# A change to a kernel

A Trainium2 kernel in Tile for eight cores. Each change is traced through the code before it is run; then its result is given, and at the end why.

## The inputs

From the reference program:

~~~python
kernel_name = 'mk_seq_postln_d2_jaxref_r4_bee1ac'
~~~

The reference program's inputs, by name, type and shape, before any split over the cores:

~~~text
L0_attn_x: bfloat16 [4, 1024, 512]
L0_attn_wq: bfloat16 [512, 512]
L0_attn_wk: bfloat16 [512, 512]
L0_attn_wv: bfloat16 [512, 512]
L0_attn_wo: bfloat16 [512, 512]
L0_attn_bo: bfloat16 [512]
L0_ffn_W1: bfloat16 [2048, 512]
L0_ffn_b1: bfloat16 [2048]
L0_ffn_W2: bfloat16 [512, 2048]
L0_ffn_b2: bfloat16 [512]
L1_attn_Wq: bfloat16 [512, 512]
L1_attn_bq: bfloat16 [512]
L1_attn_Wk: bfloat16 [512, 512]
L1_attn_bk: bfloat16 [512]
L1_attn_Wv: bfloat16 [512, 512]
L1_attn_bv: bfloat16 [512]
L1_attn_Wo: bfloat16 [512, 512]
L1_attn_bo: bfloat16 [512]
L1_ffn_W0: bfloat16 [2048, 512]
L1_ffn_bias0: bfloat16 [2048]
L1_ffn_W1: bfloat16 [512, 2048]
L1_ffn_bias1: bfloat16 [512]
~~~

## The kernel

This version passes the check below.

~~~python
import math
import numpy as np
from concourse import mybir, bass
from concourse.libnrt import get_dma_mask_from_physical, PhysicalAddress, logical_to_physical_core_id
F32 = mybir.dt.float32
BF = mybir.dt.bfloat16
FP16 = mybir.dt.float16
ALU = mybir.AluOpType
AF = mybir.ActivationFunctionType
AX = mybir.AxisListType
GROUPS = [list(range(8))]
ALL8 = ("core_a", "core_b", "hbm")
def input_shard_spec():
    return {
        "L0_attn_x": (("core_a", "core_b"), None, None),
        "L0_attn_wq": (None, "hbm"),
        "L0_attn_wk": (None, "hbm"),
        "L0_attn_wv": (None, "hbm"),
        "L0_ffn_W1": (ALL8, None),
        "L0_ffn_W2": (None, ALL8),
        "L1_attn_Wq": (ALL8, None),
        "L1_attn_Wk": (ALL8, None),
        "L1_attn_Wv": (ALL8, None),
        "L1_attn_Wo": (ALL8, None),
        "L1_ffn_W0": (ALL8, None),
        "L1_ffn_W1": (None, ALL8),
    }
class Peers:
    def __init__(self, tc):
        self.tc = tc
    def arms(self):
        return self.tc.SwitchCoreId([mybir.EngineType.Pool], n=128)
    @staticmethod
    def target(arm, rank):
        d = logical_to_physical_core_id(
            arm.logical - arm.logical % 8 + rank, arm.node_id_4, trn_type="TRN2")
        mask = get_dma_mask_from_physical(int(arm) % 128, d)
        return PhysicalAddress.from_phys(d), mask
    @staticmethod
    def incoming(arm, ranks):
        n = 0
        base = arm.logical - arm.logical % 8
        for r in ranks:
            s = logical_to_physical_core_id(base + r, arm.node_id_4, trn_type="TRN2")
            d = logical_to_physical_core_id(arm.logical, arm.node_id_4, trn_type="TRN2")
            n += bin(get_dma_mask_from_physical(s, d)).count("1")
        return n
def kernel(tc, ins, outs):
    nc = tc.nc
    out = outs[0]
    pid = nc.partition_id()
    half = pid % 2
    PE, ACT, DVE, POOL, SP = nc.tensor, nc.scalar, nc.vector, nc.gpsimd, nc.sync
    SCALE = 1.0 / math.sqrt(32.0)
    MAGIC = 12582912.0
    peers = Peers(tc)
    decay = np.exp(-np.arange(1024, dtype=np.float64) / 1024.0)
    dk = decay.reshape(2, 2, 2, 128).transpose(1, 3, 0, 2).reshape(2, 128, 4)
    dec_dram = nc.inline_tensor(
        np.ascontiguousarray(np.concatenate([dk, 1e-6 / dk], axis=2).astype(np.float32)), name="decay_tab")
    eye = np.eye(128, dtype=np.float32)
    bf = mybir.dt.np(BF)
    eyeb_dram = nc.inline_tensor(eye.astype(bf), name="eyeb_tab")
    cm = np.where(np.arange(128)[:, None] <= np.arange(128)[None, :], 3.0e38, 0.0)
    cm_dram = nc.inline_tensor(cm.astype(bf), name="cmask_tab")
    bm = np.zeros((128, 132), dtype=np.float32)
    for j in range(4):
        bm[j * 32:(j + 1) * 32, j * 32:(j + 1) * 32] = 1.0
        bm[j * 32:(j + 1) * 32, 128 + j] = 1.0
    f32_dram = nc.inline_tensor(np.ascontiguousarray(np.concatenate([eye, bm, bm], axis=1)), name="f32_tab")
    with tc.sbuf_pool(name="const", bufs=1) as cst, \
         tc.sbuf_pool(name="wts", bufs=1) as wp, \
         tc.manual_schedule(engines={mybir.EngineType.PE, mybir.EngineType.Activation, mybir.EngineType.DVE}):
        at_cm = tc.sbuf_pool(name="attn", bufs=1)
        at = at_cm.__enter__()
        pool = {}
        ps_cm = tc.psum_pool(name="ps1", bufs=1)
        pool["p"] = ps_cm.__enter__()
        bufs = {"s": 3, "a": 1, "m": 1}
        def psS(shape, dt, name):
            return pool["p"].tile(shape, dt, tag="s", bufs=bufs["s"], name=name)
        def psA(shape, dt, name):
            return pool["p"].tile(shape, dt, tag="a", bufs=bufs["a"], name=name)
        def psM(shape, dt, name):
            return pool["p"].tile(shape, dt, tag="m", bufs=bufs["m"], name=name)
        xin = at.tile([128, 8, 512], BF, name="xin")
        xd = ins["L0_attn_x"]
        def load_x(eng, t0, n):
            eng.dma_start(out=xin[:, t0:t0 + n, :],
                          in_=xd[0, t0 * 128:(t0 + n) * 128, :].rearrange("(t p) d -> p t d", p=128))
        wq = at.tile([128, 4, 256], BF, name="wq")
        wk = at.tile([128, 4, 256], BF, name="wk")
        wv = at.tile([128, 4, 256], BF, name="wv")
        w1n = at.tile([128, 2, 512], BF, name="w1n")
        w2n = at.tile([128, 4, 256], BF, name="w2n")
        qkn = wp.tile([128, 512], BF, name="qkn")
        von = wp.tile([128, 512], BF, name="von")
        f0n = wp.tile([128, 2, 512], BF, name="f0n")
        f1n = wp.tile([128, 4, 256], BF, name="f1n")
        identb = cst.tile([128, 128], BF, name="identb")
        cmask = cst.tile([128, 128], BF, name="cmask")
        f32t = cst.tile([128, 392], F32, name="f32t")
        identf = f32t[:, 0:128]
        bmask = f32t[:, 128:392].rearrange("p (a b) -> p a b", a=2)
        def load_c(eng, tl, nm):
            eng.dma_start(out=tl[:], in_=ins[nm][:, :].rearrange("(c p) d -> p c d", p=128))
        load_x(SP, 0, 2)
        ACT.dma_start(out=identb[:], in_=eyeb_dram[:, :])
        load_c(ACT, wk, "L0_attn_wk")
        load_c(SP, wq, "L0_attn_wq")
        load_c(ACT, w1n, "L0_ffn_W1")
        load_x(SP, 2, 2)
        load_c(ACT, w2n, "L0_ffn_W2")
        load_c(SP, wv, "L0_attn_wv")
        SP.dma_start(out=cmask[:], in_=cm_dram[:, :])
        SP.dma_start(out=f32t[:], in_=f32_dram[:, :])
        load_x(SP, 4, 2)
        load_x(SP, 6, 2)
        SP.dma_start(out=qkn[0:64, :], in_=ins["L1_attn_Wq"][:, :])
        SP.dma_start(out=qkn[64:128, :], in_=ins["L1_attn_Wk"][:, :])
        SP.dma_start(out=von[0:64, :], in_=ins["L1_attn_Wv"][:, :])
        SP.dma_start(out=von[64:128, :], in_=ins["L1_attn_Wo"][:, :])
        load_c(SP, f0n, "L1_ffn_W0")
        load_c(SP, f1n, "L1_ffn_W1")
        bst = cst.tile([36, 128], BF, name="bstage")
        SP.dma_start(out=bst[0:16, :], in_=ins["L0_ffn_b1"][:].rearrange("(c p) -> c p", p=128))
        SP.dma_start(out=bst[16:32, :], in_=ins["L1_ffn_bias0"][:].rearrange("(c p) -> c p", p=128))
        SP.dma_start(out=bst[32:36, :], in_=ins["L1_attn_bq"][:].rearrange("(c p) -> c p", p=128))
        wo = wp.tile([128, 4, 512], BF, name="wo")
        wod = ins["L0_attn_wo"]
        SP.dma_start(out=wo[:, 0:2, :], in_=wod[bass.ds(half * 256, 256), :].rearrange("(c p) d -> p c d", p=128))
        SP.dma_start(out=wo[:, 2:4, :], in_=wod[bass.ds(256 - half * 256, 256), :].rearrange("(c p) d -> p c d", p=128))
        xown = wp.tile([128, 4, 512], BF, name="xown")
        for q in range(2):
            SP.dma_start(out=xown[:, 2 * q:2 * q + 2, :],
                         in_=xd[0, bass.ds(half * 256 + q * 512, 256), :].rearrange("(t p) d -> p t d", p=128))
        brow = cst.tile([1, 5, 512], BF, name="brow")
        for i, nm in enumerate(("L0_attn_bo", "L1_attn_bk", "L1_attn_bv", "L1_attn_bo", "L1_ffn_bias1")):
            SP.dma_start(out=brow[:, i, :], in_=ins[nm][None, :])
        b2bc = cst.tile([128, 512], BF, name="b2bc")
        SP.dma_start(out=b2bc[:], in_=ins["L0_ffn_b2"][:].partition_broadcast(128))
        dtab = cst.tile([128, 8], F32, name="dtab")
        SP.dma_start(out=dtab[:], in_=dec_dram[bass.ds(half, 1), :, :].rearrange("o p c -> (o p) c"))
        ACT.preload_act_table_set("natural_log_exp_and_others")
        ones = cst.tile([128, 512], BF, name="ones")
        DVE.memset(ones[:], 1.0)
        zeros = cst.tile([1, 32], BF, name="zeros")
        DVE.memset(zeros[:], 0.0)
        onesf = cst.tile([128, 128], F32, name="onesf")
        DVE.memset(onesf[:], 1.0)
        epsc = cst.tile([128, 3], F32, name="epsc")
        DVE.memset(epsc[:, 0:1], 1e-5)
        DVE.memset(epsc[:, 1:2], MAGIC)
        DVE.memset(epsc[:, 2:3], -0.5)
        def warm(n):
            pw = psA([128, 512], F32, "warm")
            for _ in range(n):
                PE.matmul(pw[:], lhsT=ones[:, 0:128], rhs=ones[:], start=True, stop=True)
        warm(7)
        xT = at.tile([128, 4, 1024], BF, name="xT")
        KQ = at.tile([128, 2, 2, 1024], BF, name="KQ")
        V = at.tile([128, 8, 256], BF, name="V")
        def make_xT(ch, eng):
            pt = psM([128, 4, 2, 128], BF, "xtp")
            for t in range(2):
                for c in range(4):
                    PE.transpose(pt[:, c, t, :], xin[:, 2 * ch + t, c * 128:(c + 1) * 128], identb[:])
            eng(xT[:, :, ch * 256:(ch + 1) * 256], pt[:].rearrange("p c t w -> p c (t w)"))
        def proj_KQ(g, ch, eng):
            ps = psM([128, 2, 256], F32, "projT")
            for k, w in ((0, wk), (1, wq)):
                for c in range(4):
                    PE.matmul(ps[:, k, :], lhsT=w[:, c, g * 128:(g + 1) * 128],
                              rhs=xT[:, c, ch * 256:(ch + 1) * 256], start=(c == 0), stop=(c == 3))
            eng(KQ[:, g, :, ch * 256:(ch + 1) * 256], ps[:])
        def proj_V(ch, eng):
            ps = psM([128, 2, 256], F32, "projV")
            for t in range(2):
                for c in range(4):
                    PE.matmul(ps[:, t, :], lhsT=xT[:, c, (2 * ch + t) * 128:(2 * ch + t + 1) * 128],
                              rhs=wv[:, c, :], start=(c == 0), stop=(c == 3))
            eng(V[:, 2 * ch:2 * ch + 2, :], ps[:])
        def gather(dst, src, stream):
            with tc.collective(replica_groups=GROUPS, stream=stream, shared_outs=[dst[:]], sems=1) as cc:
                inc = cc.remote_dma_broadcast_einops(dst[:], src[:], remote_sem=cc.sems[0], repeat="R p f -> S p R f")
                cc.wait_inc(cc.sems[0], inc, acquire=[dst[:]])
        am = cst.tile([128, 2], F32, name="am")
        amx = cst.tile([1, 2], F32, name="amx")
        amg = cst.tile([1, 8, 2], F32, name="amg")
        dl = cst.tile([1, 4], F32, name="dl")
        dlb = cst.tile([128, 4], F32, name="dlb")
        sh1 = wp.tile([128, 2048], BF, name="sh1")
        sh2 = wp.tile([128, 1024], BF, name="sh2")
        sh3 = wp.tile([128, 2048], BF, name="sh3")
        WF = wp.tile([128, 8, 2048], BF, name="WF")
        WA = wp.tile([128, 8, 1024], BF, name="WA")
        WG = wp.tile([128, 8, 2048], BF, name="WG")
        T = [at.tile([128, 1024], BF, name="T%d" % i) for i in range(2)]
        wflat = [w1n[:].rearrange("p a b -> p (a b)"), w2n[:].rearrange("p a b -> p (a b)")]
        cp = cst.tile([128, 4], F32, name="cp")
        cnts = cst.tile([1, 4], F32, name="cnts")
        cng = cst.tile([1, 8, 4], F32, name="cng")
        al = cst.tile([1, 4], F32, name="al")
        aln = cst.tile([1, 2, 2], F32, name="aln")
        alb = cst.tile([128, 4], F32, name="alb")
        bcolf = cst.tile([128, 36], F32, name="bcolf")
        def absmax(i):
            DVE.tensor_reduce(am[:, i:i + 1], wflat[i], axis=AX.X, op=ALU.max, apply_absolute_value=True)
        def absmax_send():
            pam = psM([1, 2, 128], F32, "pam")
            for i in range(2):
                PE.transpose(pam[:, i, :], am[:, i:i + 1], identf)
            DVE.tensor_reduce(amx[:], pam[:], axis=AX.X, op=ALU.max)
            gather(amg, amx, "amax")
        def thresholds():
            DVE.tensor_reduce(dl[:, 0:2], amg[:].rearrange("p r k -> p k r"), axis=AX.X, op=ALU.max)
            DVE.tensor_scalar(dl[:, 2:4], dl[:, 0:2], -0.05, None, op0=ALU.mult)
            DVE.tensor_scalar(dl[:, 0:2], dl[:, 0:2], 0.05, None, op0=ALU.mult)
            pdl = psM([128, 4], F32, "pdl")
            PE.matmul(pdl[:], lhsT=onesf[0:1, :], rhs=dl[:], start=True, stop=True)
            DVE.tensor_copy(dlb[:], pdl[:])
        def ternarize(i):
            A = at.tile([128, 1024], BF, name="mA")
            B = at.tile([128, 1024], BF, name="mB")
            DVE.tensor_scalar(A[:], wflat[i], dlb[:, i:i + 1], None, op0=ALU.is_gt)
            DVE.tensor_scalar(B[:], wflat[i], dlb[:, 2 + i:3 + i], None, op0=ALU.is_lt)
            DVE.tensor_tensor(T[i][:], A[:], B[:], op=ALU.subtract)
        def trans_block(dst_aps, src_aps, eng=None):
            pt = psM([128, len(src_aps), 128], BF, "wtp")
            for j, s in enumerate(src_aps):
                PE.transpose(pt[:, j, :], s, identb[:])
            (eng or DVE.tensor_copy)(dst_aps, pt[:])
        def wf1():
            trans_block(sh1[:, 0:1024].rearrange("p (c k) -> p c k", c=8),
                        [T[0][:, h * 512 + c * 128:h * 512 + (c + 1) * 128] for c in range(4) for h in range(2)])
        def wf2():
            trans_block(sh1[:, 1024:2048].rearrange("p (h k) -> p h k", h=8),
                        [T[1][:, o * 256 + h * 128:o * 256 + (h + 1) * 128] for h in range(2) for o in range(4)])
            gather(WF, sh1, "wf")
        s2 = sh2[:].rearrange("p (c m) -> p c m", c=4)
        def wa1():
            trans_block(s2[:, :, 0:128], [qkn[:, c * 128:(c + 1) * 128] for c in range(4)])
        def wa2():
            trans_block(s2[:, :, 128:256], [von[:, c * 128:(c + 1) * 128] for c in range(4)])
            gather(WA, sh2, "wa")
        def wg():
            trans_block(sh3[:, 0:1024].rearrange("p (c k) -> p c k", c=8),
                        [f0n[:, h, c * 128:(c + 1) * 128] for c in range(4) for h in range(2)], ACT.copy)
            trans_block(sh3[:, 1024:2048].rearrange("p (c k) -> p c k", c=8),
                        [f1n[:, o, h * 128:(h + 1) * 128] for h in range(2) for o in range(4)], ACT.copy)
            gather(WG, sh3, "wg")
        def count(i):
            P = at.tile([128, 1024], BF, name="mP")
            DVE.tensor_tensor_reduce(P[:], T[i][:], wflat[i], 1.0, 0.0, ALU.mult, ALU.add, cp[:, 2 * i:2 * i + 1])
            DVE.tensor_tensor_reduce(P[:], T[i][:], T[i][:], 1.0, 0.0, ALU.mult, ALU.add, cp[:, 2 * i + 1:2 * i + 2])
        def count_send():
            pc = psM([1, 4], F32, "pcnt")
            PE.matmul(pc[:], lhsT=onesf[:, 0:1], rhs=cp[:], start=True, stop=True)
            DVE.tensor_copy(cnts[:], pc[:])
            gather(cng, cnts, "cnt")
        def alphas():
            DVE.tensor_reduce(al[:], cng[:].rearrange("p r k -> p k r"), axis=AX.X, op=ALU.add)
            alv = al[:].rearrange("p (i k) -> p i k", k=2)
            DVE.tensor_scalar(aln[:, :, 1:2], alv[:, :, 1:2], 1.0, None, op0=ALU.max)
            DVE.reciprocal(aln[:, :, 1:2], aln[:, :, 1:2])
            DVE.tensor_tensor(aln[:, :, 0:1], alv[:, :, 0:1], aln[:, :, 1:2], op=ALU.mult)
            pal = psM([128, 4], F32, "pal")
            PE.matmul(pal[:], lhsT=onesf[0:1, :], rhs=aln[:].rearrange("p i k -> p (i k)"), start=True, stop=True)
            DVE.tensor_copy(alb[:], pal[:])
            pbc = psM([128, 36], BF, "pbc")
            PE.transpose(pbc[:], bst[:], identb[0:36, 0:36])
            DVE.tensor_copy(bcolf[:], pbc[:])
        x1 = wp.tile([128, 4, 512], FP16, name="x1")
        x1T = wp.tile([128, 4, 512], FP16, name="x1T")
        lnp = wp
        lnst = {}
        def ln_bn(src, k):
            st6 = lnp.tile([128, 6], F32, name="bst6", bufs=4)
            DVE.bn_stats(st6[:], src)
            mv = lnp.tile([128, 2], F32, name="bmv", bufs=4)
            DVE.bn_aggr(mv[:], st6[:])
            lnst[k] = [mv, lnp.tile([128, 1], F32, name="brs", bufs=4)]
        def ln_rs(k, how):
            mv, rs = lnst[k]
            if how == "lnexp":
                ACT.activation(rs[:], mv[:, 1:2], AF.Ln, bias=epsc[:, 0:1])
                ACT.activation(rs[:], rs[:], AF.Exp, scale=-0.5)
            elif how == "rsqrt":
                ACT.activation(rs[:], mv[:, 1:2], AF.Abs_reciprocal_sqrt, bias=epsc[:, 0:1])
            else:
                POOL.tensor_scalar(rs[:], mv[:, 1:2], 1e-5, None, op0=ALU.add)
                POOL.tensor_tensor(rs[:], rs[:], epsc[:, 2:3], op=ALU.pow)
        def ln_ap(dst, src, k):
            mv, rs = lnst[k]
            DVE.tensor_scalar(dst, src, mv[:, 0:1], rs[:], op0=ALU.subtract, op1=ALU.mult)
        def ln_all(dst, src, k, how):
            ln_bn(src, k)
            ln_rs(k, how)
            ln_ap(dst, src, k)
        def transp(dst, src, ident, dt, t, eng):
            pt = psM([128, 4, 128], dt, "trp")
            for c in range(4):
                PE.transpose(pt[:, c, :], src[:, c * 128:(c + 1) * 128], ident[:])
            eng(dst[:, :, t * 128:(t + 1) * 128], pt[:])
        identh = cst.tile([128, 128], FP16, name="identh")
        ctx = at.tile([128, 4, 2, 256], BF, name="ctx")
        cx = wp.tile([128, 2, 4, 256], BF, name="cx")
        def exchange_ctx(qh):
            with tc.collective(replica_groups=GROUPS, stream="ctx%d" % qh, shared_outs=[cx[:, qh, 2:4, :]], sems=1) as cc:
                for arm in peers.arms():
                    me = arm.logical % 8
                    pa, mask = peers.target(arm, me ^ 1)
                    cc.remote_dma(cx[:, qh, 2:4, :], ctx[:, 2 * qh + 1 - me % 2, :, :], remote_sem=cc.sems[0],
                                  pid=pa.pnc, routing_id=pa.rid, dma_engine_mask=mask)
                    cc.wait_inc(cc.sems[0], peers.incoming(arm, [me ^ 1]), acquire=[cx[:, qh, 2:4, :]])
            DVE.tensor_copy(cx[:, qh, 0:2, :].rearrange("p g w -> p (g w)"),
                            ctx[:, bass.ds(half + 2 * qh, 1), :, :].rearrange("p o g w -> p (o g w)"))
        wops = {}
        def wo_mm(t):
            q, w = t // 2, t % 2
            ps = wops[t] = psM([128, 512], F32, "wops")
            PE.matmul(ps[:], lhsT=ones[0:1, 0:128], rhs=brow[:, 0, :], start=True, stop=False)
            PE.matmul(ps[:], lhsT=identb[:], rhs=xown[:, t, :], start=False, stop=False)
            for c in range(4):
                PE.matmul(ps[:], lhsT=cx[:, q, c, w * 128:(w + 1) * 128], rhs=wo[:, c, :], start=False, stop=(c == 3))
        def wo_out(t):
            z = at.tile([128, 512], F32, name="zS", bufs=2)
            DVE.tensor_copy(z[:], wops[t][:])
            wops[t] = z
            ln_bn(z[:], t)
        steps = [(g, qc, kp) for g in range(2) for qc in range(4) for kp in range(qc + 1)]
        Pt = {}
        def scores(i):
            g, qc, kp = steps[i]
            diag = kp == qc
            wid = 384 if diag else 512
            for hp in range(2):
                st = psS([128, 2, 512], F32, "st")
                for k in range(2):
                    off = 128 if diag and k else 0
                    for hh in range(2):
                        r = (hp * 2 + hh) * 32
                        PE.matmul(st[:, hh, k * 256:k * 256 + 256 - off],
                                  lhsT=KQ[r:r + 32, g, 0, (2 * kp + k) * 128:(2 * kp + k + 1) * 128],
                                  rhs=KQ[r:r + 32, g, 1, qc * 256 + off:(qc + 1) * 256],
                                  start=True, stop=True, tile_position=(r, 0))
                P = at.tile([128, 2, 512], BF, name="P", bufs=6)
                ACT.activation(P[:, :, 0:wid], st[:, :, 0:wid], AF.Exp, scale=SCALE)
                Pt[i, hp] = P
        def causal(i):
            g, qc, kp = steps[i]
            if kp == qc:
                for hp in range(2):
                    Pv = Pt[i, hp][:].rearrange("p h (k w) -> p h k w", k=2)[:, :, :, 0:128]
                    DVE.tensor_tensor(Pv, Pv, cmask[:, None, None, :].to_broadcast([128, 2, 2, 128]), op=ALU.min)
        cur = {}
        def values(i):
            g, qc, kp = steps[i]
            diag = kp == qc
            if kp == 0:
                cur["acc"] = psA([128, 2, 256], F32, "acc")
                for h in range(4):
                    PE.matmul(cur["acc"][h * 32:(h + 1) * 32].rearrange("p a b -> p (a b)"), lhsT=zeros[0:1, :],
                              rhs=ones[0:1, :], start=True, stop=False, tile_position=(0, h * 32))
            acc = cur["acc"]
            for w in range(2):
                for k in range(2):
                    off = 128 if diag and k else 0
                    for h in range(4):
                        PE.matmul(acc[h * 32:(h + 1) * 32, w, off:256],
                                  lhsT=ones[:, 0:32] if w else V[:, 2 * kp + k, g * 128 + h * 32:g * 128 + (h + 1) * 32],
                                  rhs=Pt[i, h // 2][:, h % 2, k * 256:k * 256 + 256 - off],
                                  start=False, stop=(diag and k == 1 and w == 1), tile_position=(0, h * 32))
            if not diag:
                return None
            src = acc
            if i + 1 < len(steps):
                src = at.tile([128, 2, 256], F32, name="accS", bufs=2)
                DVE.tensor_copy(src[:], acc[:])
            rec = at.tile([128, 256], F32, name="rec", bufs=2)
            ACT.activation(rec[:], src[:, 1, :], AF.Ln)
            ACT.activation(rec[:], rec[:], AF.Exp, scale=-1.0)
            def finish():
                DVE.tensor_tensor(ctx[:, qc, g, :], src[:, 0, :], rec[:], op=ALU.mult)
            return finish
        dcopy, acopy = DVE.tensor_copy, ACT.copy
        def warmM(n):
            pw = psM([128, 512], F32, "warmM")
            for _ in range(n):
                PE.matmul(pw[:], lhsT=ones[:, 0:128], rhs=ones[:], start=True, stop=True)
        pre = {
            0: [lambda: proj_V(0, dcopy), lambda: make_xT(1, acopy), lambda: proj_KQ(0, 1, dcopy)],
            2: [lambda: make_xT(2, dcopy), lambda: proj_KQ(0, 2, dcopy)],
            5: [lambda: proj_KQ(0, 3, dcopy)],
        }
        fill = {
            0: [lambda: absmax(0)],
            1: [lambda: proj_V(1, dcopy), lambda: absmax(1)],
            2: [absmax_send],
            3: [lambda: proj_V(2, dcopy)],
            4: [lambda: make_xT(3, dcopy), thresholds],
            5: [lambda: ternarize(0)],
            6: [lambda: proj_V(3, dcopy), lambda: ternarize(1)],
            7: [wf1, lambda: warmM(1)],
            8: [wf2, lambda: warmM(1)],
            90: [lambda: proj_KQ(1, 0, dcopy)],
            9: [lambda: proj_KQ(1, 1, dcopy)], 10: [lambda: count(0)],
            11: [lambda: proj_KQ(1, 2, dcopy), lambda: count(1)], 12: [count_send],
            13: [lambda: dcopy(identh[:], identb[:]), lambda: warmM(1)],
            14: [lambda: exchange_ctx(0), lambda: proj_KQ(1, 3, dcopy)],
            15: [wa1, lambda: warmM(1)],
            16: [wa2, lambda: warmM(1)],
            17: [lambda: wo_mm(0), lambda: wo_out(0)],
            18: [lambda: ln_rs(0, "lnexp"), lambda: wo_mm(1), lambda: wo_out(1), lambda: ln_ap(x1[:, 0, :], wops[0][:], 0)],
            19: [lambda: ln_rs(1, "lnexp"), lambda: transp(x1T, x1[:, 0, :], identh, FP16, 0, dcopy),
                 lambda: ln_ap(x1[:, 1, :], wops[1][:], 1)],
        }
        pre[9] = fill.pop(90)
        make_xT(0, acopy)
        proj_KQ(0, 0, acopy)
        scores(0)
        causal(0)
        fin_ = None
        for i in range(len(steps)):
            last = i + 1 == len(steps)
            for f in pre.get(i, ()):
                f()
            if not last:
                scores(i + 1)
            for f in fill.get(i, ()):
                f()
            if fin_:
                fin_()
            fin_ = values(i)
            if not last:
                causal(i + 1)
        fin_()
        exchange_ctx(1)
        transp(x1T, x1[:, 1, :], identh, FP16, 1, dcopy)
        alphas()
        at_cm.__exit__(None, None, None)
        ps_cm.__exit__(None, None, None)
        ps_cm = tc.psum_pool(name="ps2", bufs=1, reuse_waits="tile")
        pool["p"] = ps_cm.__enter__()
        bufs.update({"s": 2, "a": 2, "m": 2})
        lt_cm = tc.sbuf_pool(name="late", bufs=1, reuse_waits="tile")
        wk_ = lt_cm.__enter__()
        def xr(name, dt):
            return wk_.tile([128, 4, 512], dt, name=name)
        def xt(name, dt):
            return wk_.tile([128, 4, 512], dt, name=name, tag="xt", bufs=2)
        WF1 = WF[:, :, 0:1024].rearrange("p r (c h) -> p r c h", c=4)
        WF2 = WF[:, :, 1024:2048].rearrange("p r (h o) -> p r h o", h=2)
        hT = wk_.tile([128, 16, 512], FP16, name="hT")
        def ffn1(xTt, W1v, bias0, scale, hf, r2):
            ps = psS([128, 4, 256], F32, "f1ps")
            for k in range(4):
                for c in range(4):
                    PE.matmul(ps[:, k, :], lhsT=W1v[:, r2 * 2 + k // 2, c, (k % 2) * 128:(k % 2 + 1) * 128],
                              rhs=xTt[:, c, hf * 256:(hf + 1) * 256], start=(c == 0), stop=(c == 3))
            for k in range(4):
                i = r2 * 4 + k
                ACT.activation(hT[:, i, hf * 256:(hf + 1) * 256], ps[:, k, :], AF.Gelu,
                               bias=bcolf[:, bias0 + i:bias0 + i + 1], scale=scale)
        ACT.preload_act_table(AF.Gelu)
        a1 = alb[:, 0:1]
        ffn1(x1T, WF1, 0, a1, 0, 0)
        wo_mm(2)
        ffn1(x1T, WF1, 0, a1, 0, 1)
        wo_mm(3)
        ln_all(x1[:, 2, :], wops[2][:], 2, "pool")
        ffn1(x1T, WF1, 0, a1, 0, 2)
        ln_all(x1[:, 3, :], wops[3][:], 3, "pool")
        transp(x1T, x1[:, 2, :], identh, FP16, 2, dcopy)
        ffn1(x1T, WF1, 0, a1, 0, 3)
        transp(x1T, x1[:, 3, :], identh, FP16, 3, dcopy)
        for r2 in range(4):
            ffn1(x1T, WF1, 0, a1, 1, r2)
        ACT.preload_act_table(AF.Abs_reciprocal_sqrt)
        y = wk_.tile([128, 4, 512], F32, name="y")
        ym = cst.tile([128, 4], F32, name="ym")
        for t in range(4):
            ps = psA([128, 512], F32, "f2ps")
            for i in range(16):
                PE.matmul(ps[:], lhsT=hT[:, i, t * 128:(t + 1) * 128], rhs=WF2[:, i // 2, i % 2, :],
                          start=(i == 0), stop=(i == 15))
            DVE.scalar_tensor_tensor(y[:, t, :], ps[:], alb[:, 2:3], b2bc[:], op0=ALU.mult, op1=ALU.add)
            DVE.tensor_reduce(ym[:, t:t + 1], y[:, t, :], axis=AX.X, op=ALU.max, apply_absolute_value=True)
        ym1 = cst.tile([128, 1], F32, name="ym1")
        DVE.tensor_reduce(ym1[:], ym[:], axis=AX.X, op=ALU.max)
        pym = psM([1, 128], F32, "pym")
        warm(2)
        PE.transpose(pym[:], ym1[:], identf)
        yx = cst.tile([1, 1], F32, name="yx")
        DVE.tensor_reduce(yx[:], pym[:], axis=AX.X, op=ALU.max)
        yg = cst.tile([1, 8, 1], F32, name="yg")
        gather(yg, yx, "ymax")
        wg()
        zps = {}
        def z_x1(t):
            zps[t] = psA([128, 512], F32, "zps")
            PE.matmul(zps[t][:], lhsT=identh[:], rhs=x1[:, t, :], start=True, stop=False)
        def warmS(n):
            pw = psS([128, 512], F32, "warmS")
            for _ in range(n):
                PE.matmul(pw[:], lhsT=ones[:, 0:128], rhs=ones[:], start=True, stop=True)
        z_x1(0)
        z_x1(1)
        warmS(4)
        pys = psM([128, 8], F32, "pys")
        PE.matmul(pys[:], lhsT=onesf[0:1, :], rhs=yg[:].rearrange("p r k -> p (r k)"), start=True, stop=True)
        warmS(4)
        ysb = cst.tile([128, 4], F32, name="ysb")
        DVE.tensor_reduce(ysb[:, 0:1], pys[:], axis=AX.X, op=ALU.max)
        DVE.tensor_scalar(ysb[:, 0:1], ysb[:, 0:1], 1.0 / 7.0, 1e-8, op0=ALU.mult, op1=ALU.add)
        DVE.reciprocal(ysb[:, 1:2], ysb[:, 0:1])
        dhi = cst.tile([128, 128], BF, name="dhi")
        DVE.tensor_scalar(dhi[:], identf, ysb[:, 0:1], None, op0=ALU.mult)
        hib = cst.tile([128, 1], BF, name="hib")
        DVE.tensor_copy(hib[:], ysb[:, 0:1])
        DVE.tensor_tensor(ysb[:, 2:3], ysb[:, 0:1], hib[:], op=ALU.subtract)
        dlo = cst.tile([128, 128], BF, name="dlo")
        DVE.tensor_scalar(dlo[:], identf, ysb[:, 2:3], None, op0=ALU.mult)
        x2, x2T = xr("x2", BF), xt("x2T", BF)
        WAv = WA[:].rearrange("p r (c m) -> p r c m", c=4)
        Kr = wk_.tile([128, 4, 512], BF, name="Kr")
        Vr = wk_.tile([128, 4, 4, 132], BF, name="Vr")
        POOL.memset(Vr[:, :, :, 128:132], 1.0)
        qts = {}
        def q_act(t):
            yt = y[:, t, :]
            ACT.activation(yt, yt, AF.Identity, bias=epsc[:, 1:2], scale=ysb[:, 1:2])
        def q_dve(t):
            qt = qts[t] = wk_.tile([128, 512], BF, name="qt", bufs=4)
            DVE.tensor_scalar(qt[:], y[:, t, :], MAGIC, 7.0, op0=ALU.subtract, op1=ALU.min)
            DVE.tensor_scalar(qt[:], qt[:], -7.0, None, op0=ALU.max)
        def z_q(t):
            PE.matmul(zps[t][:], lhsT=dhi[:], rhs=qts[t][:], start=False, stop=False)
            PE.matmul(zps[t][:], lhsT=dlo[:], rhs=qts[t][:], start=False, stop=True)
        kvps = {}
        def kv(t, k):
            if k == 0:
                kvps[t] = psS([128, 2, 512], F32, "kvps")
            ps = kvps[t]
            b0, m0 = ((1, 64), (2, 128))[k]
            PE.matmul(ps[:, k, :], lhsT=ones[0:1, 0:128], rhs=brow[:, b0, :], start=True, stop=False)
            for c in range(4):
                PE.matmul(ps[:, k, :], lhsT=x2T[:, c, t * 128:(t + 1) * 128],
                          rhs=WAv[:, :, c, m0:m0 + 64], start=False, stop=(c == 3))
        def k_out(t):
            ACT.activation(Kr[:, t, :], kvps[t][:, 0, :], AF.Relu, scale=dtab[:, t:t + 1])
        def v_out(t):
            DVE.tensor_copy(Vr[:, t, :, 0:128], kvps[t][:, 1, :].rearrange("p (m k) -> p m k", m=4))
        def x2_T(t):
            transp(x2T, x2[:, t, :], identb, BF, t, acopy)
        def bn(t):
            ln_bn(zps[t][:], t)
            ln_rs(t, "rsqrt")
        def ap(t):
            ln_ap(x2[:, t, :], zps[t][:], t)
        for t in range(4):
            q_act(t)
        q_dve(0)
        z_q(0)
        q_dve(1)
        z_q(1)
        bn(0)
        q_dve(2)
        ap(0)
        warmS(3)
        x2_T(0)
        z_x1(2)
        z_q(2)
        bn(1)
        q_dve(3)
        ap(1)
        kv(0, 0)
        x2_T(1)
        z_x1(3)
        z_q(3)
        k_out(0)
        bn(2)
        ap(2)
        kv(0, 1)
        kv(1, 0)
        x2_T(2)
        k_out(1)
        v_out(0)
        bn(3)
        ap(3)
        kv(1, 1)
        kv(2, 0)
        x2_T(3)
        k_out(2)
        v_out(1)
        kv(2, 1)
        kv(3, 0)
        k_out(3)
        v_out(2)
        kv(3, 1)
        v_out(3)
        QTl = wk_.tile([128, 4, 512], BF, name="QTl")
        def q_proj(m):
            ps = psM([128, 512], F32, "qps")
            for c in range(4):
                for k in range(2):
                    PE.matmul(ps[k * 64:(k + 1) * 64, :], lhsT=WAv[:, 2 * m + k, c, 0:64], rhs=x2T[:, c, :],
                              start=(c == 0), stop=(c == 3), tile_position=(0, k * 64))
            ACT.activation(QTl[:, m, :], ps[:], AF.Relu, bias=bcolf[:, 32 + m:33 + m])
        q_proj(0)
        kvp = wk_.tile([128, 4, 132], F32, name="kvp")
        for mp in range(2):
            pk = psA([128, 2, 132], F32, "pk")
            for mm in range(2):
                m = mp * 2 + mm
                for t in range(4):
                    PE.matmul(pk[:, mm, :], lhsT=Kr[:, t, m * 128:(m + 1) * 128], rhs=Vr[:, t, m, :],
                              start=(t == 0), stop=(t == 3))
            DVE.tensor_tensor(kvp[:, mp * 2:mp * 2 + 2, :], pk[:], bmask, op=ALU.mult)
        kvr = wk_.tile([128, 4, 132], F32, name="kvr")
        with tc.collective(replica_groups=GROUPS, stream="kv", shared_outs=[kvr[:]], sems=1) as cc:
            for arm in peers.arms():
                me = arm.logical % 8
                pa, mask = peers.target(arm, me ^ 1)
                cc.remote_dma(kvr[:], kvp[:], remote_sem=cc.sems[0],
                              pid=pa.pnc, routing_id=pa.rid, dma_engine_mask=mask)
                cc.wait_inc(cc.sems[0], peers.incoming(arm, [me ^ 1]), acquire=[kvr[:]])
        for m in range(1, 4):
            q_proj(m)
        warmS(2)
        kvb = wk_.tile([128, 4, 132], BF, name="kvb")
        DVE.tensor_tensor(kvb[:], kvp[:], kvr[:], op=ALU.add)
        aoT = xt("aoT", BF)
        x3, x3T = xr("x3", FP16), xt("x3T", FP16)
        aos = []
        for tp in range(2):
            ps = psS([128, 2, 512], F32, "nps")
            pd = psA([128, 2, 16], F32, "dps")
            for tt in range(2):
                t = tp * 2 + tt
                for m in range(4):
                    lq = QTl[:, m, t * 128:(t + 1) * 128]
                    PE.matmul(ps[:, tt, m * 128:(m + 1) * 128], lhsT=lq, rhs=kvb[:, m, 0:128], start=True, stop=True)
                    PE.matmul(pd[:, tt, m * 4:(m + 1) * 4], lhsT=lq, rhs=kvb[:, m, 128:132], start=True, stop=True)
            rd = wk_.tile([128, 2, 16, 1], F32, name="rd", bufs=2)
            DVE.tensor_tensor(rd[:, :, :, 0], pd[:], dtab[:, 4 + 2 * tp:6 + 2 * tp, None].to_broadcast([128, 2, 16]),
                              op=ALU.add)
            DVE.reciprocal(rd[:, :, :, 0], rd[:, :, :, 0])
            for tt in range(2):
                ao = wk_.tile([128, 16, 32], BF, name="ao", bufs=4)
                DVE.tensor_tensor(ao[:], ps[:, tt, :].rearrange("p (h k) -> p h k", k=32),
                                  rd[:, tt].to_broadcast([128, 16, 32]), op=ALU.mult)
                aos.append(ao)
        pos = {}
        def ao_T(t):
            transp(aoT, aos[t][:].rearrange("p h k -> p (h k)"), identb, BF, t, acopy)
        def lwo(t):
            po = pos[t] = psA([128, 512], F32, "lwo")
            PE.matmul(po[:], lhsT=ones[0:1, 0:128], rhs=brow[:, 3, :], start=True, stop=False)
            PE.matmul(po[:], lhsT=identb[:], rhs=x2[:, t, :], start=False, stop=False)
            for c in range(4):
                PE.matmul(po[:], lhsT=aoT[:, c, t * 128:(t + 1) * 128], rhs=WAv[:, :, c, 192:256], start=False, stop=(c == 3))
        def bn3(t, how):
            ln_bn(pos[t][:], t)
            ln_rs(t, how)
        def ap3(t):
            ln_ap(x3[:, t, :], pos[t][:], t)
        WG1 = WG[:, :, 0:1024].rearrange("p r (c h) -> p r c h", c=4)
        WG2 = WG[:, :, 1024:2048].rearrange("p r (h o) -> p r h o", h=2)
        warmS(2)
        ao_T(0)
        ao_T(1)
        lwo(0)
        ao_T(2)
        lwo(1)
        ao_T(3)
        bn3(0, "rsqrt")
        bn3(1, "rsqrt")
        ap3(0)
        lwo(2)
        ap3(1)
        transp(x3T, x3[:, 0, :], identh, FP16, 0, acopy)
        bn3(2, "pool")
        lwo(3)
        transp(x3T, x3[:, 1, :], identh, FP16, 1, acopy)
        bn3(3, "pool")
        ap3(2)
        ap3(3)
        ACT.preload_act_table(AF.Gelu)
        ffn1(x3T, WG1, 16, 1.0, 0, 0)
        transp(x3T, x3[:, 2, :], identh, FP16, 2, dcopy)
        ffn1(x3T, WG1, 16, 1.0, 0, 1)
        transp(x3T, x3[:, 3, :], identh, FP16, 3, dcopy)
        ffn1(x3T, WG1, 16, 1.0, 0, 2)
        ffn1(x3T, WG1, 16, 1.0, 0, 3)
        for r2 in range(4):
            ffn1(x3T, WG1, 16, 1.0, 1, r2)
        ACT.preload_act_table(AF.Abs_reciprocal_sqrt)
        x4 = xr("x4", BF)
        fw = WF[:].rearrange("p (t a) d -> p t (a d)", t=4)
        for t in range(4):
            ps = psA([128, 512], F32, "g2ps")
            PE.matmul(ps[:], lhsT=ones[0:1, 0:128], rhs=brow[:, 4, :], start=True, stop=False)
            PE.matmul(ps[:], lhsT=identh[:], rhs=x3[:, t, :], start=False, stop=False)
            for i in range(16):
                PE.matmul(ps[:], lhsT=hT[:, i, t * 128:(t + 1) * 128], rhs=WG2[:, i // 2, i % 2, :],
                          start=False, stop=(i == 15))
            ln_all(x4[:, t, :], ps[:], t, "rsqrt")
            ft = fw[:, t, :].rearrange("p (r d) -> p r d", r=8)
            r0 = (t // 2) * 512 + (t % 2) * 128
            with tc.collective(replica_groups=GROUPS, stream="out%d" % t, shared_outs=[fw[:, t, :]], sems=1) as cc:
                for arm in tc.SwitchCoreId([mybir.EngineType.Pool, mybir.EngineType.SP], n=128):
                    me = arm.logical % 8
                    if me:
                        pa, mask = peers.target(arm, 0)
                        cc.remote_dma(ft[:, me, :], x4[:, t, :], remote_sem=cc.sems[0],
                                      pid=pa.pnc, routing_id=pa.rid, dma_engine_mask=mask)
                    else:
                        SP.dma_start(out=out[0, r0:r0 + 128, :], in_=x4[:, t, :])
                        cc.wait_entry_barrier(synchronizes=[fw[:, t, :]])
                        cc.wait_inc(cc.sems[0], peers.incoming(arm, range(1, 8)), acquire=[fw[:, t, :]])
                        SP.dma_start(out=out[1:4, r0:r0 + 128, :].rearrange("b w d -> w b d"), in_=ft[:, 2:8:2, :])
                        SP.dma_start(out=out[0:4, r0 + 256:r0 + 384, :].rearrange("b w d -> w b d"), in_=ft[:, 1:8:2, :])
        lt_cm.__exit__(None, None, None)
        ps_cm.__exit__(None, None, None)
~~~

## The check

Each version is built for the chip and then run in the instruction-level simulator with its race detector on. The run must end, and the outputs must be finite and agree with the reference within bounds. A version can fail by a data race, a semaphore race, a deadlock, NaN or inf, wrong values, a read of memory that it has not written, or a refusal by the build. The simulator fills memory that was never written with NaN and refuses most reads of bytes that still belong to an earlier tile. Tile gives a tile its slot at its first write; tiles of one tag take their slots in the order in which the code first writes them, while other ready work may be reordered; a deadlock over slots is found when the kernel is built.

## Change 1, to the kernel above

~~~diff
--- before.py
+++ after.py
@@ -76,7 +76,7 @@
         pool = {}
         ps_cm = tc.psum_pool(name="ps1", bufs=1)
         pool["p"] = ps_cm.__enter__()
-        bufs = {"s": 3, "a": 1, "m": 1}
+        bufs = {"s": 2, "a": 2, "m": 2}
         def psS(shape, dt, name):
             return pool["p"].tile(shape, dt, tag="s", bufs=bufs["s"], name=name)
         def psA(shape, dt, name):
@@ -166,20 +166,25 @@
                 for c in range(4):
                     PE.transpose(pt[:, c, t, :], xin[:, 2 * ch + t, c * 128:(c + 1) * 128], identb[:])
             eng(xT[:, :, ch * 256:(ch + 1) * 256], pt[:].rearrange("p c t w -> p c (t w)"))
-        def proj_KQ(g, ch, eng):
-            ps = psM([128, 2, 256], F32, "projT")
-            for k, w in ((0, wk), (1, wq)):
-                for c in range(4):
-                    PE.matmul(ps[:, k, :], lhsT=w[:, c, g * 128:(g + 1) * 128],
-                              rhs=xT[:, c, ch * 256:(ch + 1) * 256], start=(c == 0), stop=(c == 3))
-            eng(KQ[:, g, :, ch * 256:(ch + 1) * 256], ps[:])
-        def proj_V(ch, eng):
-            ps = psM([128, 2, 256], F32, "projV")
-            for t in range(2):
-                for c in range(4):
-                    PE.matmul(ps[:, t, :], lhsT=xT[:, c, (2 * ch + t) * 128:(2 * ch + t + 1) * 128],
-                              rhs=wv[:, c, :], start=(c == 0), stop=(c == 3))
-            eng(V[:, 2 * ch:2 * ch + 2, :], ps[:])
+        part = {}
+        def proj_KQ(g, ch, k, eng=None):
+            if k == 0:
+                part["kq"] = psM([128, 2, 256], F32, "projT")
+            ps = part["kq"]
+            for c in range(4):
+                PE.matmul(ps[:, k, :], lhsT=(wk, wq)[k][:, c, g * 128:(g + 1) * 128],
+                          rhs=xT[:, c, ch * 256:(ch + 1) * 256], start=(c == 0), stop=(c == 3))
+            if k:
+                (eng or DVE.tensor_copy)(KQ[:, g, :, ch * 256:(ch + 1) * 256], ps[:])
+        def proj_V(ch, t, eng=None):
+            if t == 0:
+                part["v"] = psM([128, 2, 256], F32, "projV")
+            ps = part["v"]
+            for c in range(4):
+                PE.matmul(ps[:, t, :], lhsT=xT[:, c, (2 * ch + t) * 128:(2 * ch + t + 1) * 128],
+                          rhs=wv[:, c, :], start=(c == 0), stop=(c == 3))
+            if t:
+                (eng or DVE.tensor_copy)(V[:, 2 * ch:2 * ch + 2, :], ps[:])
         def gather(dst, src, stream):
             with tc.collective(replica_groups=GROUPS, stream=stream, shared_outs=[dst[:]], sems=1) as cc:
                 inc = cc.remote_dma_broadcast_einops(dst[:], src[:], remote_sem=cc.sems[0], repeat="R p f -> S p R f")
@@ -316,37 +321,33 @@
             DVE.tensor_copy(cx[:, qh, 0:2, :].rearrange("p g w -> p (g w)"),
                             ctx[:, bass.ds(half + 2 * qh, 1), :, :].rearrange("p o g w -> p (o g w)"))
         wops = {}
-        def wo_mm(t):
+        def wo_mm(t, parts=(0, 1)):
             q, w = t // 2, t % 2
-            ps = wops[t] = psM([128, 512], F32, "wops")
-            PE.matmul(ps[:], lhsT=ones[0:1, 0:128], rhs=brow[:, 0, :], start=True, stop=False)
-            PE.matmul(ps[:], lhsT=identb[:], rhs=xown[:, t, :], start=False, stop=False)
-            for c in range(4):
+            if 0 in parts:
+                ps = wops[t] = psM([128, 512], F32, "wops")
+                PE.matmul(ps[:], lhsT=ones[0:1, 0:128], rhs=brow[:, 0, :], start=True, stop=False)
+                PE.matmul(ps[:], lhsT=identb[:], rhs=xown[:, t, :], start=False, stop=False)
+            ps = wops[t]
+            for c in [2 * z + y for z in parts for y in range(2)]:
                 PE.matmul(ps[:], lhsT=cx[:, q, c, w * 128:(w + 1) * 128], rhs=wo[:, c, :], start=False, stop=(c == 3))
-        def wo_out(t):
-            z = at.tile([128, 512], F32, name="zS", bufs=2)
-            DVE.tensor_copy(z[:], wops[t][:])
-            wops[t] = z
-            ln_bn(z[:], t)
-        steps = [(g, qc, kp) for g in range(2) for qc in range(4) for kp in range(qc + 1)]
+        steps = [(g, qc, kp) for qc in range(4) for g in range(2) for kp in range(qc + 1)]
         Pt = {}
-        def scores(i):
+        def scores(i, hp):
             g, qc, kp = steps[i]
             diag = kp == qc
             wid = 384 if diag else 512
-            for hp in range(2):
-                st = psS([128, 2, 512], F32, "st")
-                for k in range(2):
-                    off = 128 if diag and k else 0
-                    for hh in range(2):
-                        r = (hp * 2 + hh) * 32
-                        PE.matmul(st[:, hh, k * 256:k * 256 + 256 - off],
-                                  lhsT=KQ[r:r + 32, g, 0, (2 * kp + k) * 128:(2 * kp + k + 1) * 128],
-                                  rhs=KQ[r:r + 32, g, 1, qc * 256 + off:(qc + 1) * 256],
-                                  start=True, stop=True, tile_position=(r, 0))
-                P = at.tile([128, 2, 512], BF, name="P", bufs=6)
-                ACT.activation(P[:, :, 0:wid], st[:, :, 0:wid], AF.Exp, scale=SCALE)
-                Pt[i, hp] = P
+            st = psS([128, 2, 512], F32, "st")
+            for k in range(2):
+                off = 128 if diag and k else 0
+                for hh in range(2):
+                    r = (hp * 2 + hh) * 32
+                    PE.matmul(st[:, hh, k * 256:k * 256 + 256 - off],
+                              lhsT=KQ[r:r + 32, g, 0, (2 * kp + k) * 128:(2 * kp + k + 1) * 128],
+                              rhs=KQ[r:r + 32, g, 1, qc * 256 + off:(qc + 1) * 256],
+                              start=True, stop=True, tile_position=(r, 0))
+            P = at.tile([128, 2, 512], BF, name="P", bufs=8)
+            ACT.activation(P[:, :, 0:wid], st[:, :, 0:wid], AF.Exp, scale=SCALE)
+            Pt[i, hp] = P
         def causal(i):
             g, qc, kp = steps[i]
             if kp == qc:
@@ -371,72 +372,60 @@
                                   lhsT=ones[:, 0:32] if w else V[:, 2 * kp + k, g * 128 + h * 32:g * 128 + (h + 1) * 32],
                                   rhs=Pt[i, h // 2][:, h % 2, k * 256:k * 256 + 256 - off],
                                   start=False, stop=(diag and k == 1 and w == 1), tile_position=(0, h * 32))
-            if not diag:
-                return None
-            src = acc
-            if i + 1 < len(steps):
-                src = at.tile([128, 2, 256], F32, name="accS", bufs=2)
-                DVE.tensor_copy(src[:], acc[:])
-            rec = at.tile([128, 256], F32, name="rec", bufs=2)
-            ACT.activation(rec[:], src[:, 1, :], AF.Ln)
-            ACT.activation(rec[:], rec[:], AF.Exp, scale=-1.0)
-            def finish():
-                DVE.tensor_tensor(ctx[:, qc, g, :], src[:, 0, :], rec[:], op=ALU.mult)
-            return finish
+            if diag:
+                rec = at.tile([128, 256], F32, name="rec", bufs=2)
+                DVE.reciprocal(rec[:], acc[:, 1, :])
+                DVE.tensor_tensor(ctx[:, qc, g, :], acc[:, 0, :], rec[:], op=ALU.mult)
         dcopy, acopy = DVE.tensor_copy, ACT.copy
-        def warmM(n):
-            pw = psM([128, 512], F32, "warmM")
-            for _ in range(n):
-                PE.matmul(pw[:], lhsT=ones[:, 0:128], rhs=ones[:], start=True, stop=True)
-        pre = {
-            0: [lambda: proj_V(0, dcopy), lambda: make_xT(1, acopy), lambda: proj_KQ(0, 1, dcopy)],
-            2: [lambda: make_xT(2, dcopy), lambda: proj_KQ(0, 2, dcopy)],
-            5: [lambda: proj_KQ(0, 3, dcopy)],
+        def ln_bnw(t):
+            ln_bn(wops[t][:], t)
+        def ln_apw(t):
+            ln_ap(x1[:, t, :], wops[t][:], t)
+        def U(f, *a, **k):
+            return lambda: f(*a, **k)
+        fill = {
+            0: ([U(make_xT, 1, acopy), U(absmax, 0)],
+                [U(proj_KQ, 0, 1, 0), U(proj_KQ, 0, 1, 1), U(proj_V, 0, 0), U(proj_V, 0, 1)]),
+            1: ([U(proj_KQ, 1, 1, 0), U(proj_KQ, 1, 1, 1), U(absmax, 1)], [U(proj_V, 1, 0), U(proj_V, 1, 1)]),
+            2: ([U(absmax_send)], [U(make_xT, 2, dcopy)]),
+            3: ([U(proj_KQ, 0, 2, 0)], [U(proj_KQ, 0, 2, 1)]),
+            4: ([U(proj_KQ, 1, 2, 0)], [U(proj_KQ, 1, 2, 1)]),
+            5: ([U(proj_V, 2, 0)], [U(proj_V, 2, 1)]),
+            6: ([U(make_xT, 3, dcopy)], [U(thresholds), U(ternarize, 0)]),
+            7: ([U(exchange_ctx, 0), U(proj_KQ, 0, 3, 0)], [U(proj_KQ, 0, 3, 1), U(ternarize, 1)]),
+            8: ([U(wf1)], []),
+            9: ([U(wf2)], [U(proj_KQ, 1, 3, 0)]),
+            10: ([U(proj_KQ, 1, 3, 1)], [U(count, 0), U(wa1)]),
+            11: ([U(wa2), U(count, 1)], [U(proj_V, 3, 0)]),
+            12: ([U(proj_V, 3, 1)], [U(count_send), U(wo_mm, 0, (0,))]),
+            13: ([U(wo_mm, 0, (1,)), U(ln_bnw, 0)], [U(wo_mm, 1, (0,))]),
+            14: ([U(wo_mm, 1, (1,)), U(ln_rs, 0, "lnexp"), U(ln_bnw, 1)], [U(ln_apw, 0), U(dcopy, identh[:], identb[:])]),
+            15: ([U(ln_rs, 1, "lnexp")], [U(ln_apw, 1), U(transp, x1T, x1[:, 0, :], identh, FP16, 0, dcopy)]),
+            16: ([], [U(transp, x1T, x1[:, 1, :], identh, FP16, 1, dcopy)]),
         }
-        fill = {
-            0: [lambda: absmax(0)],
-            1: [lambda: proj_V(1, dcopy), lambda: absmax(1)],
-            2: [absmax_send],
-            3: [lambda: proj_V(2, dcopy)],
-            4: [lambda: make_xT(3, dcopy), thresholds],
-            5: [lambda: ternarize(0)],
-            6: [lambda: proj_V(3, dcopy), lambda: ternarize(1)],
-            7: [wf1, lambda: warmM(1)],
-            8: [wf2, lambda: warmM(1)],
-            90: [lambda: proj_KQ(1, 0, dcopy)],
-            9: [lambda: proj_KQ(1, 1, dcopy)], 10: [lambda: count(0)],
-            11: [lambda: proj_KQ(1, 2, dcopy), lambda: count(1)], 12: [count_send],
-            13: [lambda: dcopy(identh[:], identb[:]), lambda: warmM(1)],
-            14: [lambda: exchange_ctx(0), lambda: proj_KQ(1, 3, dcopy)],
-            15: [wa1, lambda: warmM(1)],
-            16: [wa2, lambda: warmM(1)],
-            17: [lambda: wo_mm(0), lambda: wo_out(0)],
-            18: [lambda: ln_rs(0, "lnexp"), lambda: wo_mm(1), lambda: wo_out(1), lambda: ln_ap(x1[:, 0, :], wops[0][:], 0)],
-            19: [lambda: ln_rs(1, "lnexp"), lambda: transp(x1T, x1[:, 0, :], identh, FP16, 0, dcopy),
-                 lambda: ln_ap(x1[:, 1, :], wops[1][:], 1)],
-        }
-        pre[9] = fill.pop(90)
         make_xT(0, acopy)
-        proj_KQ(0, 0, acopy)
-        scores(0)
-        causal(0)
-        fin_ = None
-        for i in range(len(steps)):
-            last = i + 1 == len(steps)
-            for f in pre.get(i, ()):
+        for k in range(2):
+            proj_KQ(0, 0, k, acopy)
+        scores(0, 0)
+        scores(0, 1)
+        for k in range(2):
+            proj_KQ(1, 0, k, acopy)
+        n = len(steps)
+        for i in range(n + 1):
+            fa, fb = fill.get(i, ((), ()))
+            if i + 1 < n:
+                scores(i + 1, 0)
+            if i:
+                values(i - 1)
+            for f in fa:
                 f()
-            if not last:
-                scores(i + 1)
-            for f in fill.get(i, ()):
+            if i + 1 < n:
+                scores(i + 1, 1)
+            if i < n:
+                causal(i)
+            for f in fb:
                 f()
-            if fin_:
-                fin_()
-            fin_ = values(i)
-            if not last:
-                causal(i + 1)
-        fin_()
         exchange_ctx(1)
-        transp(x1T, x1[:, 1, :], identh, FP16, 1, dcopy)
         alphas()
         at_cm.__exit__(None, None, None)
         ps_cm.__exit__(None, None, None)
~~~

### Trace

1. Hunks in order.
 - `bufs` for pool `ps1` goes from s=3, a=1, m=1 to s=2, a=2, m=2.
 - `proj_KQ` and `proj_V` are split into halves that share one psM tile through `part`.
 - `wo_mm` gets `parts`. `wo_out`, with its SBUF copy `zS`, goes.
 - `steps` is reordered with qc outermost.
 - `scores` takes `hp`, and `P` has 8 buffers.
 - `values` ends with a DVE reciprocal and multiply straight from `acc`. `accS`, Ln/Exp and `finish` go.
 - `warmM` and `pre` go. `ln_bnw`, `ln_apw`, `U` and a two-list `fill` come.
 - The driving loop runs n+1 trips, with `values(i - 1)` one trip late.
 - The second x1T transpose moves from after `exchange_ctx(1)` into fill 16.

2. PSUM space. A tag "s" tile is [128,2,512] F32, 4 KiB, two banks. The largest "a" tile is [128,512] F32, one bank. The largest "m" tiles are [128,512] F32 and the [128,8,128] BF of `wtp`, each 2 KiB, one bank. The new sum is 2*2+2+2 = 8 banks and the old one was 3*2+1+1 = 8. It fits exactly. SBUF pool `attn`: `P` gains 2*2 KiB, while `zS` (2*2 KiB) and `accS` (2*2 KiB) leave, so it shrinks.

3. Step numbering: qc0 is 0 (g0) and 1 (g1); qc1 is 2,3 and 4,5; qc2 is 6-8 and 9-11; qc3 is 12-15 and 16-19. So n=20, and trips run 0 to 20. Trip 20 does only `values(19)`.

4. Is every KQ chunk written before its scores? `scores(s, .)` is issued in trip s-1.
 - Steps 0 and 1 need (0,0) and (1,0). (0,0) precedes `scores(0, 0)` and (1,0) precedes the loop.
 - Step 2, trip 1, needs (0,1): fill 0 second list, after `make_xT` 1 in the first list.
 - Step 4, trip 3, needs (1,1): fill 1.
 - Step 6, trip 5, needs (0,2): fill 3, with `make_xT` 2 in fill 2.
 - Step 9, trip 8, needs (1,2): fill 4.
 - Step 12, trip 11, needs (0,3): fill 7, with `make_xT` 3 in fill 6.
 - Step 16, trip 15, needs (1,3): first half in fill 9, second half and copy in fill 10.
 All eight come earlier in program order.

5. The same for V. `values(0)` in trip 1 uses chunk 0, from fill 0. `values(3)` in trip 4 uses chunk 1, from fill 1. `values(8)` in trip 9 uses chunk 2, from fill 5. `values(15)` in trip 16 uses chunk 3, finished by `U(proj_V, 3, 1)` in fill 12.

6. Does the mask land before its reader? `causal(i)` is issued in trip i, after the exps of step i in trip i-1 (before the loop for step 0). `values(i)` follows in trip i+1. A diagonal P is written over 0:384. `causal` touches 0:128 and 256:384, and `values` reads 0:256 and 256:384, so no unwritten column is read. When `values(i - 1)` is issued, live P tiles are two of step i-1, two of step i and one of step i+1: five, then six, of eight.

7. PE, ACT and DVE follow written order. Could a tile wait for a slot whose last reader is written later?
 - "s": (i+1,0) takes the slot of (i,0), whose exp was written a trip earlier.
 - "a": `warm`, then one acc per (qc,g). An acc ends with two DVE reads in its own `values` call, and the next acc takes the other slot.
 - "m": `projT` of (1,3) opens in fill 9 and closes in fill 10 with no psM tile between. `projV` 3 opens in fill 11 and closes in fill 12, likewise.
 - Fill 12 then takes `pcnt` and `wops[0]`. Fill 13 takes `wops[1]` in `pcnt`'s slot, freed by `DVE.tensor_copy(cnts[:], pc[:])`. Both wops now fill the tag, and the next psM tile is the `transp` in fill 15. It needs the slot of `wops[0]`, last read by `U(ln_apw, 0)` in fill 14. The `transp` in fill 16 needs that of `wops[1]`, last read by `U(ln_apw, 1)` in fill 15.
 - `alphas` takes its tiles after those copies.
 No wait points forward in program order.

8. Can splitting a group upset the accumulate bits? The Trainium skill's PSUM page states that a first matmul clears bits over its whole bank and the quadrants written. For `projT`, k=1's `start` clears after k=0's four matmuls have finished, so only bits are lost and no sum is continued. For `wops`, start is issued once under `if 0 in parts`. Between the parts PE writes only st and acc, all in other banks. Part (1,) gives c=2,3, and stop falls on c==3. The default (0,1) yields 0,1,2,3 for the later `wo_mm(2)` and `wo_mm(3)`.

9. Are the row tiles of `scores` kept out of one bank? hh=0 and hh=1 write `st[:, hh, ...]`, one bank each. hp=0 and hp=1 are separate tiles. A slot is reused only after the exp that read it, so no bank meets two row tiles at once.

10. New DVE operands. `DVE.reciprocal(rec[:], acc[:, 1, :])` has one PSUM input. The multiply takes acc from PSUM and rec from SBUF. The Trainium skill allows a VectorE instruction one PSUM tensor input, so both are legal. The ones matmuls put the same denominator in all 32 partitions of a head, so 1/denominator equals the old exp(-ln d). `bn_stats` and `ln_ap` on wops read PSUM once each, as the late `ln_all` calls do.

11. Is ctx complete at `exchange_ctx(0)`, moved to fill 7? It needs qc 0 and 1 for both g. Their last writer is `values(5)`, in trip 6. The dynamic copy with base 0 selects qc 0 or 1, both written. `exchange_ctx(1)` follows trip 20's `values(19)`. Each qh has its own `cx` region and stream.

12. Could the new collective order (amax, ctx0, wf, wa, cnt, ctx1) hang? PE needs `cx` at fill 12, which depends on the peer's trip 6. `thresholds` at fill 6 needs every core's fill 2. Those sends depend only on earlier work, and every core has the same order. No cycle is visible.

13. The quantising chain. absmax 0 and 1 (fills 0, 1) precede the send in fill 2; thresholds and ternarize 0 are in fill 6, ternarize 1 in fill 7, `wf1` in 8 and `wf2` in 9; count 0 and 1 in 10 and 11, then the send in 12. `identh` is written in fill 14 and first read in fill 15. `ln_rs` 0 in fill 14 and 1 in fill 15 precede their `ln_apw`.

14. Names. `U` binds arguments when the dict is built. `wops` is read inside `ln_bnw` and `ln_apw` at call time. Slices such as `x1[:, 0, :]` are taken before the first write, as `s2` of `sh2` is. The removed `wo_out`, `warmM` and `fin_` have no remaining users.

15. Weighing. The riskiest new access is holding both wops tiles in the two "m" slots across trips, closed by `U(ln_apw, 0)` being written before the `transp` of fill 15. The next is ctx in fill 7, closed by `values(5)` in trip 6. No fault was found, so the forecast is that the version passes.

Verdict before the run: it passes the check (chance of passing: 88 in 100).

### Result

The version passed the check.

## Why change 1 passed

A near version deadlocked:

~~~text
concourse.bass_interp.DeadlockException: Deadlock detected!
Tile pcnt_1209 (needed by I-1210, InstMatmult from kernel.py::263) is waiting for a slot of tag 'm' of pool 'ps1' (bufs=2); all of that tag's slots are held by wops_1154, wops_1204.
If the tiles on a line above must be live at the same time, raise bufs= for their tag or give some of them another tag.
Core 0, ins I-1211, InstTensorCopy from kernel.py::264 deadlocked waiting for instruction I-1210, InstMatmult from kernel.py::263 to complete in instruction I-1211
[cut]
~~~

From that version to this one:

~~~diff
--- before.py
+++ after.py
@@ -397,7 +397,7 @@
             9: ([U(wf2)], [U(proj_KQ, 1, 3, 0)]),
             10: ([U(proj_KQ, 1, 3, 1)], [U(count, 0), U(wa1)]),
-            11: ([U(wa2)], [U(proj_V, 3, 0)]),
-            12: ([U(proj_V, 3, 1)], [U(wo_mm, 0, (0,)), U(count, 1)]),
-            13: ([U(wo_mm, 0, (1,)), U(ln_bnw, 0)], [U(wo_mm, 1, (0,)), U(count_send)]),
+            11: ([U(wa2), U(count, 1)], [U(proj_V, 3, 0)]),
+            12: ([U(proj_V, 3, 1)], [U(count_send), U(wo_mm, 0, (0,))]),
+            13: ([U(wo_mm, 0, (1,)), U(ln_bnw, 0)], [U(wo_mm, 1, (0,))]),
             14: ([U(wo_mm, 1, (1,)), U(ln_rs, 0, "lnexp"), U(ln_bnw, 1)], [U(ln_apw, 0), U(dcopy, identh[:], identb[:])]),
             15: ([U(ln_rs, 1, "lnexp")], [U(ln_apw, 1), U(transp, x1T, x1[:, 0, :], identh, FP16, 0, dcopy)]),
~~~

The easiest place to break was tag "m", which change 1 sets to two slots while `wops` tiles are now held across trips. `wops[0]` is taken at `U(wo_mm, 0, (0,))` and last read by `U(ln_apw, 0)` in fill 14; `wops[1]` is taken at `U(wo_mm, 1, (0,))` and last read by `U(ln_apw, 1)` in fill 15. From fill 13 until `U(ln_apw, 0)`, both slots are theirs, so any other psM tile first written in that stretch has to wait for that read.

The near version wrote `U(count_send)` right after `U(wo_mm, 1, (0,))` in fill 13. Its message names `pcnt_1209` waiting on tag 'm', held by `wops_1154` and `wops_1204`. PE and DVE run in written order, so the `pcnt` matmul blocked the second half of `wo_mm(1)` in fill 14. The DVE copy of `pcnt`, which the message shows waiting for that matmul, stood ahead of `ln_apw` 0, the read that would free a slot.

Here `count_send` stands in fill 12 before `U(wo_mm, 0, (0,))`. `pcnt` is freed by `DVE.tensor_copy(cnts[:], pc[:])`, and `wops[1]` takes its slot. `count(1)` moved to fill 11 so that `cp` is complete first. The next psM tile, the `transp` of fill 15, follows `U(ln_apw, 0)`. The rule, that on in-order engines a slot's release must not be written behind its next taker when the release, or work ahead of it on its engine, waits for that taker or for work behind it, comes from the message and the code.

The trace in hindsight. Step 7 decided it: it walked tag "m" through fills 12 to 16 and named the reads that free each `wops` tile, including `pcnt` before `wops[1]`. Its claim that each acc "ends with two DVE reads in its own `values` call" holds for the diagonal call that closes the acc.

Two details are false, and neither bears on the result. Step 12 places PE's need of the peer's data at fill 12, but `U(wo_mm, 0, (0,))` reads only c=0 and 1 of `cx`, the half that the core copies from its own `ctx`; the peer's half, c=2 and 3, is first read by `U(wo_mm, 0, (1,))` in fill 13. Step 6's "then six" is one too many: the exp that writes the second P of step i+1 waits for score matmuls that PE runs after `values(i - 1)`, so the two P tiles of step i-1 have been read by then and at most five are live.

Step 12 ended on "No cycle is visible" rather than a proof; the pass settles that doubt for the simulator, as it does the slot order of step 7 and the eight-bank sum of step 2. Step 9's row-tile order rests on slot reuse; a chip run of it is not run.

To carry over. When a change keeps PSUM tiles of one tag live across several steps of a manually ordered kernel, list every first write of that tag between a tile's first write and its last read, and where live tiles plus new ones exceed `bufs`, check that the release, or work ahead of it on its engine, does not wait for the new taker or for work behind it.
